# A change to a kernel

A Trainium2 kernel in Tile for eight cores. Each change is traced through the code before it is run; then its result is given, and at the end why.

## The inputs

From the reference program:

~~~python
kernel_name = 'mk_adaln_d1_jaxref_r8_6dfbe1'
~~~

The reference program's inputs, by name, type and shape, before any split over the cores:

~~~text
L0_attn_x: bfloat16 [4, 512, 128]
L0_attn_Wqkv: bfloat16 [384, 128]
L0_attn_bqkv: bfloat16 [384]
L0_attn_gq: bfloat16 [128]
L0_attn_gk: bfloat16 [128]
L0_attn_Wout: bfloat16 [128, 128]
L0_attn_bout: bfloat16 [128]
L0_attn_gout: bfloat16 [128]
L0_ffn_w_router: bfloat16 [8, 128]
L0_ffn_w_gate: bfloat16 [8, 256, 128]
L0_ffn_w_up: bfloat16 [8, 256, 128]
L0_ffn_w_down: bfloat16 [8, 128, 256]
L0_ffn_ln_gamma: bfloat16 [128]
L0_ffn_ln_beta: bfloat16 [128]
L0_c: bfloat16 [4, 128]
L0_wmod: bfloat16 [128, 768]
~~~

## The kernel

This version passes the check below.

~~~python
import numpy as np
import concourse.bass as bass
from concourse import mybir
from concourse.libnrt import (
    PhysicalAddress,
    get_dma_mask_from_physical,
    logical_to_physical_core_id,
)
from concourse.masks import make_identity
F32 = mybir.dt.float32
BF16 = mybir.dt.bfloat16
ACT = mybir.ActivationFunctionType
ALU = mybir.AluOpType
P = 128
GROUPS = [list(range(8))]
def input_shard_spec():
    return {
        "L0_attn_x": (("core_a", "core_b"), None, None),
        "L0_c": (("core_a", "core_b"), None),
    }
def _const_pack():
    eye = np.eye(P, dtype=np.float32)
    perm = np.concatenate([eye[:, 0::2], eye[:, 1::2]], axis=1)
    swap = np.concatenate([eye[:, 1::2], eye[:, 0::2]], axis=1)
    kd_head = (np.arange(P) % 64) // 4
    vd_head = np.arange(P) // 8
    mask = (kd_head[:, None] == vd_head[None, :]).astype(np.float32)
    mask16 = (kd_head[:, None] == np.arange(16)[None, :]).astype(np.float32)
    return np.concatenate([perm, swap, 0.5 * eye, mask, mask16], axis=1)
def _rope_angles():
    inv = 1.0 / (10000.0 ** (np.arange(0, 8, 2, dtype=np.float32) / 8.0))
    return np.outer(np.arange(512, dtype=np.float32), inv).astype(np.float32)
def _rope_k():
    f = _rope_angles()
    c, s = np.tile(np.cos(f), (1, 16)), np.tile(np.sin(f), (1, 16))
    t = np.concatenate([c, -s, s, c], axis=1)
    t = t.reshape(2, P, 2, 256).transpose(1, 0, 2, 3)
    return np.ascontiguousarray(t.reshape(P, 1024))
def _rope_q():
    f = _rope_angles()
    c, s = np.tile(np.cos(f), (1, 32)), np.tile(np.sin(f), (1, 32))
    s[:, :64] *= -1.0
    t = np.stack([c, s])
    t = t.reshape(2, 2, P, 2, P).transpose(1, 4, 0, 3, 2)
    return np.ascontiguousarray(t.reshape(2 * P, 512))
def kernel(tc, ins, outs):
    import ml_dtypes
    nc = tc.nc
    V, S, T, G, SP = nc.vector, nc.scalar, nc.tensor, nc.gpsimd, nc.sync
    bf = ml_dtypes.bfloat16
    cpack_d = nc.inline_tensor(_const_pack().astype(bf), name="cpack")
    ropek_d = nc.inline_tensor(_rope_k().astype(bf), name="ropek")
    ropeq_d = nc.inline_tensor(_rope_q().astype(bf), name="ropeq")
    x_d, out_d = ins["L0_attn_x"], outs[0]
    wqkv_d = ins["L0_attn_Wqkv"]
    bqkv_d = ins["L0_attn_bqkv"]
    def as_row(ap):
        return ap.rearrange("(o d) -> o d", o=1)
    def as_col(ap):
        return ap.rearrange("(p o) -> p o", o=1)
    with (
        tc.sbuf_pool(name="sb", bufs=1) as sb,
        tc.sbuf_pool(name="wk", bufs=3) as wk,
    ):
        def t_(shape, dt, name):
            return sb.tile(shape, dt, name=name)
        halfp = T.partition_id() % 2
        xs = t_([P, 4, P], BF16, "xs")
        ccol = t_([P, 1], BF16, "ccol")
        wmod = t_([P, 768], BF16, "wmod")
        wq = t_([P, 3, P], BF16, "wq")
        ident = t_([P, P], BF16, "ident")
        cp = t_([P, 528], BF16, "cp")
        perm, swap, ihalf = cp[:, 0:128], cp[:, 128:256], cp[:, 256:384]
        mask, mask16 = cp[:, 384:512], cp[:, 512:528]
        gkb = t_([P, P], BF16, "gkb")
        brow = t_([1, 256], BF16, "brow")
        cols = t_([P, 2], BF16, "cols")
        rows = t_([P, 4, P], BF16, "rows")
        wo = t_([P, P], BF16, "wo")
        wr = t_([8, P], BF16, "wr")
        ropek = t_([P, 4, 256], BF16, "ropek")
        ropeq = t_([P, 2, 256], BF16, "ropeq")
        x_o = t_([P, 2, P], BF16, "x_o")
        with nc.allow_non_contiguous_dma(reason="small vectors"):
            SP.dma_start(ccol[:], as_col(ins["L0_c"][0, :]))
            SP.dma_start(xs[:].rearrange("p (h t) d -> p h t d", h=2), x_d[0, :, :].rearrange("(h p t) d -> p h t d", h=2, p=P, t=2))
            G.dma_start(wmod[:], ins["L0_wmod"][:, :])
            make_identity(nc, ident[:])
            SP.dma_start(wq[:], wqkv_d[:, :].rearrange("(j c) d -> c j d", j=3))
            SP.dma_start(brow[:], as_row(bqkv_d[128:384]))
            SP.dma_start(gkb[:], as_row(ins["L0_attn_gk"][:]).to_broadcast([P, P]))
            SP.dma_start(cp[:], cpack_d[:, :])
            half = SP.partition_id() % 2
            SP.dma_start(ropek[:], ropek_d[:, :].rearrange("p (i c) -> p i c", i=4))
            G.dma_start(cols[:, 0:1], as_col(bqkv_d[0:128]))
            G.dma_start(cols[:, 1:2], as_col(ins["L0_attn_gq"][:]))
            SP.dma_start(ropeq[:], ropeq_d[bass.ds(half * 128, 128), :].rearrange("p (s c) -> p s c", s=2))
            SP.dma_start(x_o[:], x_d[0, bass.ds(half * 256, 256), :].rearrange("(p t) d -> p t d", t=2))
            G.dma_start(wo[:], ins["L0_attn_Wout"][:, :])
            for i, n in enumerate(["L0_attn_gout", "L0_attn_bout"]):
                G.dma_start(rows[:, i, :], as_row(ins[n][:]).to_broadcast([P, P]))
            G.dma_start(wr[:], ins["L0_ffn_w_router"][:, :])
            for i, n in enumerate(["L0_ffn_ln_gamma", "L0_ffn_ln_beta"]):
                G.dma_start(rows[:, 2 + i, :], as_row(ins[n][:]).to_broadcast([P, P]))
        epsc = t_([P, 3], F32, "epsc")
        V.memset(epsc[:, 0:1], 1e-5)
        V.memset(epsc[:, 1:2], 1.1920929e-07)
        V.memset(epsc[:, 2:3], 1.1920929e-07 * 1e-12)
        eps_ln, eps_rms, eps_q = epsc[:, 0:1], epsc[:, 1:2], epsc[:, 2:3]
        warm = t_([P, 3], F32, "warm")
        S.activation(warm[:, 0:1], eps_ln, ACT.Silu)
        wgT = t_([P, 1, 2048], BF16, "wgT")
        wuT = t_([P, 1, 2048], BF16, "wuT")
        SP.dma_start_transpose(wgT[:], ins["L0_ffn_w_gate"][:, :, :].rearrange("e f d -> (e f) d"))
        SP.dma_start_transpose(wuT[:], ins["L0_ffn_w_up"][:, :, :].rearrange("e f d -> (e f) d"))
        wdT = t_([P, 2, 1024], BF16, "wdT")
        SP.dma_start_transpose(wdT[:], ins["L0_ffn_w_down"][:, :, :].rearrange("e d f -> (e d) f"))
        onesf = t_([P, P], F32, "onesf")
        V.memset(onesf[:], 1.0)
        meanf = t_([P, P], F32, "meanf")
        V.memset(meanf[:], -1.0 / P)
        ones_row = t_([1, P], BF16, "ones_row")
        V.memset(ones_row[:], 1.0)
        ones_col = t_([P, 1], BF16, "ones_col")
        V.memset(ones_col[:], 1.0)
        gath = t_([P, 8, 256], BF16, "gath")
        V.memset(gath[:], 0.0)
        def rsqrt(out, in_, scale, eps):
            n = in_.shape[-1]
            sd = wk.tile([P, 4], F32, name="sd")
            S.activation(sd[:, 0:n], in_, ACT.Sqrt, scale=scale, bias=eps)
            V.reciprocal(out, sd[:, 0:n])
            return sd
        with tc.psum_pool(name="ps", bufs=2) as ps, tc.psum_pool(name="pk", bufs=4) as pkp:
            st = t_([P, 4, 6], F32, "st")
            mv = t_([P, 4, 2], F32, "mv")
            rs = t_([P, 4], F32, "rs")
            xn = t_([P, 4, P], BF16, "xn")
            hT = t_([P, 4, P], BF16, "hT")
            for h in range(2):
                for i in (2 * h, 2 * h + 1):
                    V.bn_stats(st[:, i, :], xs[:, i, :])
                for i in (2 * h, 2 * h + 1):
                    V.bn_aggr(mv[:, i, :], st[:, i, :])
                rsqrt(rs[:, 2 * h : 2 * h + 2], mv[:, 2 * h : 2 * h + 2, 1], 1.0, eps_ln)
            sc32 = t_([P, 1], F32, "sc32")
            S.activation(sc32[:], ccol[:, 0:1], ACT.Silu)
            sc2 = t_([P, 2], BF16, "sc2")
            V.tensor_copy(sc2[:, 0:1], sc32[:])
            V.tensor_tensor(sc2[:, 1:2], sc32[:], sc2[:, 0:1], op=ALU.subtract)
            pm = ps.tile([P, 4], F32, tag="a", name="pm")
            for j, blk in enumerate([0, 1, 3, 4]):
                for k in range(2):
                    T.matmul(pm[:, j : j + 1], lhsT=wmod[:, blk * 128 : blk * 128 + 128], rhs=sc2[:, k : k + 1], start=(k == 0), stop=(k == 1))
            mcol = t_([P, 4], F32, "mcol")
            V.tensor_copy(mcol[:], pm[:])
            mc1 = t_([P, 4], F32, "mc1")
            V.tensor_scalar(mc1[:], pm[:], 1.0, None, op0=ALU.add)
            sa, ca1, sb_, cb1 = mcol[:, 0:1], mc1[:, 1:2], mcol[:, 2:3], mc1[:, 3:4]
            wqT = t_([P, 256], BF16, "wqT")
            wkT = t_([P, 384], BF16, "wkT")
            pw = ps.tile([P, 512], F32, tag="a", name="pw")
            ev, od = ident[:, bass.ds(0, 64, step=2)], ident[:, bass.ds(1, 64, step=2)]
            for b, m in enumerate([ev, od]):
                T.matmul(pw[:, b * 64 : b * 64 + 64], lhsT=wq[:, 1, :], rhs=m, start=True, stop=True)
            T.matmul(pw[:, 128:256], lhsT=wq[:, 2, :], rhs=ident[:], start=True, stop=True)
            pw2 = ps.tile([P, 256], F32, tag="b", name="pw2")
            for b, m in enumerate([ev, od, od, ev]):
                T.matmul(pw2[:, b * 64 : 64 + b * 64], lhsT=wq[:, 0, :], rhs=m, start=True, stop=True)
            two = "p (two i) -> p two i"
            gk_p = gkb[:].rearrange("p (i two) -> p two i", two=2)
            S.activation(wkT[:, 0:128], pw[:, 0:128], ACT.Copy)
            S.activation(wkT[:, 256:384], pw[:, 128:256], ACT.Copy)
            V.tensor_tensor(wkT[:, 128:256].rearrange(two, two=2), pw[:, 0:128].rearrange(two, two=2), gk_p, op=ALU.mult)
            S.activation(wqT[:], pw2[:], ACT.Copy)
            brk = t_([1, 384], BF16, "brk")
            bk_p = brow[0:1, 0:128].rearrange("p (i two) -> p two i", two=2)
            G.tensor_copy(brk[0:1, 0:128].rearrange(two, two=2), bk_p)
            G.tensor_tensor(brk[0:1, 128:256].rearrange(two, two=2), bk_p, gk_p[0:1], op=ALU.mult)
            G.tensor_copy(brk[0:1, 256:384], brow[0:1, 128:256])
            pks = [pkp.tile([P, 384], F32, tag="k", name=f"pk{i}") for i in range(4)]
            for i in range(4):
                T.matmul(pks[i][:], lhsT=ones_row[:], rhs=brk[0:1, :], start=True, stop=False)
            ptr = ps.tile([P, 4, P], BF16, tag="a", name="ptr")
            for i in range(4):
                V.tensor_scalar(xn[:, i, :], xs[:, i, :], mv[:, i, 0:1], rs[:, i : i + 1], op0=ALU.subtract, op1=ALU.mult)
                T.transpose(ptr[:, i, :], xn[:, i, :], ident[:])
            S.activation(hT[:, 0:2, :], ptr[:, 0:2, :], ACT.Identity, bias=sa, scale=ca1)
            V.tensor_scalar(hT[:, 2:4, :], ptr[:, 2:4, :], ca1, sa, op0=ALU.mult, op1=ALU.add)
            pc = ps.tile([P, 4], F32, tag="b", name="pc")
            T.matmul(pc[:, 0:2], lhsT=perm, rhs=cols[:], start=True, stop=True)
            T.matmul(pc[:, 2:4], lhsT=swap, rhs=cols[:], start=True, stop=True)
            qc = t_([P, 4], F32, "qc")
            V.tensor_copy(qc[:], pc[:])
            ropeqg = t_([P, 2, 256], BF16, "ropeqg")
            for s in range(2):
                V.tensor_scalar(ropeqg[:, s, :], ropeq[:, s, :], qc[:, 2 * s + 1 : 2 * s + 2], None, op0=ALU.mult)
            kf = t_([P, 4, P], BF16, "kf")
            v1 = t_([P, 4, 129], BF16, "v1")
            V.memset(v1[:, :, 128:129], 1.0)
            ssq = t_([P, 4], F32, "ssq")
            junk = t_([P, P], BF16, "junk")
            rk = t_([P, 4], F32, "rk")
            prod = t_([P, 4, 256], BF16, "prod")
            su = t_([P, 4, P], BF16, "su")
            for i in range(4):
                T.matmul(pks[i][:], lhsT=hT[:, i, :], rhs=wkT[:], start=False, stop=True)
            pq = ps.tile([P, 2, 256], F32, tag="b", name="pq")
            hTf = hT[:].rearrange("p i c -> p (i c)")
            for s in range(2):
                T.matmul(pq[:, s, :], lhsT=wqT[:, s * 128 : s * 128 + 128], rhs=hTf[:, bass.ds(halfp * 256, 256)], start=True, stop=True)
            for i in range(4):
                S.activation(junk[:], pks[i][:, 0:128], ACT.Square, accum_out=ssq[:, i : i + 1])
                if i % 2 == 1:
                    rsqrt(rk[:, i - 1 : i + 1], ssq[:, i - 1 : i + 1], 1.0 / 128, eps_rms)
            for i in range(4):
                pv = prod[:, i, :].rearrange("p (s c) -> p s c", s=2)
                V.tensor_tensor(pv, pks[i][:, 128:256].unsqueeze(1).to_broadcast([P, 2, 128]), ropek[:, i, :].rearrange("p (s c) -> p s c", s=2), op=ALU.mult)
                S.activation(v1[:, i, 0:128], pks[i][:, 256:384], ACT.Copy)
                pr = prod[:, i, :].rearrange("p (s u c) -> p s u c", s=2, u=2)
                V.tensor_tensor(su[:, i, :].rearrange("p (s c) -> p s c", s=2), pr[:, :, 0, :], pr[:, :, 1, :], op=ALU.add)
                V.tensor_scalar(kf[:, i, :], su[:, i, :], 0.0, rk[:, i : i + 1], op0=ALU.max, op1=ALU.mult)
            qa = t_([P, 2, 256], BF16, "qa")
            for s in range(2):
                V.scalar_tensor_tensor(qa[:, s, :], pq[:, s, :], qc[:, 2 * s : 2 * s + 1], ropeqg[:, s, :], op0=ALU.add, op1=ALU.mult)
            sqq = t_([P, 256], BF16, "sqq")
            S.activation(sqq[:], pq[:, 0, :], ACT.Square, bias=qc[:, 0:1])
            qs = t_([P, 256], BF16, "qs")
            V.tensor_tensor(qs[:], qa[:, 0, :], qa[:, 1, :], op=ALU.add)
            qfT = t_([P, 256], BF16, "qfT")
            V.tensor_scalar(qfT[:], qs[:], 0.0, None, op0=ALU.max)
            pkv = ps.tile([P, 129], F32, tag="b", name="pkv")
            for i in range(4):
                T.matmul(pkv[:], lhsT=kf[:, i, :], rhs=v1[:, i, :], start=(i == 0), stop=(i == 3))
            pss = ps.tile([P, 2], F32, tag="a", name="pss")
            for i in range(2):
                T.matmul(pss[:, i : i + 1], lhsT=sqq[:, i * 128 : i * 128 + 128], rhs=ones_col[:], start=True, stop=True)
            eq = t_([P, 2], F32, "eq")
            S.activation(eq[:], pss[:], ACT.Sqrt, scale=1e-12 / 128, bias=eps_q)
            kvm = t_([P, 144], BF16, "kvm")
            V.tensor_scalar(kvm[:, 128:144], mask16, pkv[:, 128:129], None, op0=ALU.mult)
            V.tensor_tensor(kvm[:, 0:128], pkv[:, 0:128], mask, op=ALU.mult)
            pden = ps.tile([P, 2, 144], F32, tag="b", name="pden")
            for i in range(2):
                T.matmul(pden[:, i, :], lhsT=qfT[:, i * 128 : i * 128 + 128], rhs=kvm[:], start=True, stop=True)
            den = t_([P, 2, 16], F32, "den")
            V.tensor_tensor(den[:], pden[:, :, 128:144], eq[:].unsqueeze(2).to_broadcast([P, 2, 16]), op=ALU.add)
            rden = t_([P, 2, 16], F32, "rden")
            V.reciprocal(rden[:], den[:])
            at = t_([P, 2, P], BF16, "at")
            paT = ps.tile([P, 256], BF16, tag="a", name="paT")
            atT = t_([P, 256], BF16, "atT")
            for i in range(2):
                V.tensor_tensor(at[:, i, :].rearrange("p (h e) -> p h e", h=16), pden[:, i, 0:128].rearrange("p (h e) -> p h e", h=16), rden[:, i, :].unsqueeze(2).to_broadcast([P, 16, 8]), op=ALU.mult)
                T.transpose(paT[:, i * 128 : i * 128 + 128], at[:, i, :], ident[:])
            V.tensor_copy(atT[:], paT[:])
            pg = pkp.tile([P, 256], F32, tag="k", name="pg")
            for j, blk in enumerate([2, 5]):
                for k in range(2):
                    T.matmul(pg[:, j * 128 : j * 128 + 128], lhsT=sc2[:, k : k + 1].to_broadcast([P, P]), rhs=wmod[:, blk * 128 : blk * 128 + 128], start=(k == 0), stop=(k == 1))
            gm = t_([P, 256], F32, "gm")
            gs = t_([P, 256], F32, "gs")
            gab = t_([P, 256], F32, "gab")
            S.activation(gm[:], pg[:], ACT.Abs, scale=2.0)
            V.tensor_scalar(gs[:], pg[:], 0.0, -0.5, op0=ALU.is_ge, op1=ALU.add)
            V.scalar_tensor_tensor(gab[:, 0:128], gm[:, 0:128], 0.5, gs[:, 0:128], op0=ALU.max, op1=ALU.mult)
            gag = t_([P, P], F32, "gag")
            G.tensor_tensor(gag[:], gab[:, 0:128], rows[:, 0, :], op=ALU.mult)
            gagb = t_([1, P], F32, "gagb")
            G.tensor_tensor(gagb[:], rows[0:1, 1, :], gag[0:1, :], op=ALU.mult)
            bor = t_([1, 256], BF16, "bor")
            G.tensor_copy(bor[0:1, 0:128], rows[0:1, 1, :])
            G.tensor_copy(bor[0:1, 128:256], gagb[:])
            woT = t_([P, 256], BF16, "woT")
            pwo = pkp.tile([P, P], F32, tag="k", name="pwo")
            T.matmul(pwo[:], lhsT=wo[:], rhs=ident[:], start=True, stop=True)
            V.tensor_copy(woT[:, 0:128], pwo[:])
            V.tensor_tensor(woT[:, 128:256], pwo[:], gag[:], op=ALU.mult)
            pwr = pkp.tile([P, 8], F32, tag="k", name="pwr")
            T.matmul(pwr[:], lhsT=wr[:], rhs=ident[0:8, 0:8], start=True, stop=True)
            pgc = pkp.tile([P, 2], F32, tag="k", name="pgc")
            T.matmul(pgc[:, 0:1], lhsT=gag[0:1, :], rhs=onesf[0:1, 0:1], start=True, stop=True)
            T.matmul(pgc[:, 1:2], lhsT=gagb[0:1, :], rhs=onesf[0:1, 0:1], start=True, stop=True)
            gcol = t_([P, 2], F32, "gcol")
            V.tensor_copy(gcol[:], pgc[:])
            wrf = t_([P, 2, 8], F32, "wrf")
            V.tensor_scalar(wrf[:, 0, :], pwr[:], cb1, None, op0=ALU.mult)
            V.tensor_scalar(wrf[:, 1, :], pwr[:], sb_, None, op0=ALU.mult)
            pct = pkp.tile([P, 2, 8], F32, tag="k", name="pct")
            T.matmul(pct[:, 0, :], lhsT=meanf[:], rhs=wrf[:, 0, :], start=True, stop=True)
            T.matmul(pct[:, 1, :], lhsT=onesf[:], rhs=wrf[:, 1, :], start=True, stop=True)
            wrc = t_([P, 3, 8], F32, "wrc")
            V.tensor_tensor(wrc[:, 0, :], pct[:, 0, :], wrf[:, 0, :], op=ALU.add)
            cc12 = t_([P, 2, 8], F32, "cc12")
            V.tensor_copy(cc12[:, 0, :], pct[:, 1, :])
            G.tensor_scalar(wrc[:, 1, :], wrc[:, 0, :], gcol[:, 0:1], None, op0=ALU.mult)
            G.tensor_scalar(wrc[:, 2, :], wrc[:, 0, :], gcol[:, 1:2], None, op0=ALU.mult)
            wrh = t_([P, 2, 8], BF16, "wrh")
            wrl = t_([P, 2, 8], BF16, "wrl")
            G.tensor_copy(wrh[:], wrc[:, 0:2, :])
            G.tensor_tensor(wrl[:], wrc[:, 0:2, :], wrh[:], op=ALU.subtract)
            pc2 = pkp.tile([P, 2, 8], F32, tag="k", name="pc2")
            T.matmul(pc2[:, 0, :], lhsT=onesf[:], rhs=wrc[:, 2, :], start=True, stop=True)
            T.matmul(pc2[:, 1, :], lhsT=wo[:], rhs=wrh[:, 1, :], start=True, stop=False)
            T.matmul(pc2[:, 1, :], lhsT=wo[:], rhs=wrl[:, 1, :], start=False, stop=True)
            V.tensor_copy(cc12[:, 1, :], pc2[:, 0, :])
            woR = t_([P, 2, 8], BF16, "woR")
            V.tensor_copy(woR[:, 0, :], pc2[:, 1, :])
            V.tensor_tensor(woR[:, 1, :], pc2[:, 1, :], woR[:, 0, :], op=ALU.subtract)
            pxo = pkp.tile([P, 256], BF16, tag="k", name="pxo")
            for i in range(2):
                T.transpose(pxo[:, i * 128 : i * 128 + 128], x_o[:, i, :], ident[:])
            xoT = t_([P, 256], BF16, "xoT")
            S.activation(xoT[:], pxo[:], ACT.Copy)
            pxr = pkp.tile([P, 2, 8], F32, tag="k", name="pxr")
            for i in range(2):
                T.matmul(pxr[:, i, :], lhsT=xoT[:, i * 128 : i * 128 + 128], rhs=wrh[:, 0, :], start=True, stop=False)
                T.matmul(pxr[:, i, :], lhsT=xoT[:, i * 128 : i * 128 + 128], rhs=wrl[:, 0, :], start=False, stop=True)
            xr = t_([P, 2, 8], F32, "xr")
            V.tensor_copy(xr[:], pxr[:])
            po = [ps.tile([P, 256], F32, tag="b", name=f"po{i}") for i in range(2)]
            so = t_([P, 2], F32, "so")
            for i in range(2):
                T.matmul(po[i][:], lhsT=ones_row[:], rhs=bor[:], start=True, stop=False)
            for i in range(2):
                T.matmul(po[i][:], lhsT=atT[:, i * 128 : i * 128 + 128], rhs=woT[:], start=False, stop=True)
                S.activation(junk[:], po[i][:, 0:128], ACT.Square, accum_out=so[:, i : i + 1])
            ppr = ps.tile([P, 2, 8], F32, tag="a", name="ppr")
            for i in range(2):
                for k in range(2):
                    T.matmul(ppr[:, i, :], lhsT=atT[:, i * 128 : i * 128 + 128], rhs=woR[:, k, :], start=(k == 0), stop=(k == 1))
            rro = t_([P, 2], F32, "rro")
            rsqrt(rro[:], so[:], 1.0 / 128, eps_rms)
            lg = t_([P, 2, 8], F32, "lg")
            V.tensor_tensor(lg[:], ppr[:], cc12[:, 1:2, :].to_broadcast([P, 2, 8]), op=ALU.add)
            x2 = t_([P, 2, P], F32, "x2")
            st2 = t_([P, 2, 6], F32, "st2")
            mv2 = t_([P, 2, 2], F32, "mv2")
            for i in range(2):
                V.scalar_tensor_tensor(x2[:, i, :], po[i][:, 128:256], rro[:, i : i + 1], x_o[:, i, :], op0=ALU.mult, op1=ALU.add)
                V.bn_stats(st2[:, i, :], x2[:, i, :])
                V.bn_aggr(mv2[:, i, :], st2[:, i, :])
            rs2 = t_([P, 2], F32, "rs2")
            sd2 = rsqrt(rs2[:], mv2[:, :, 1], 1.0, eps_ln)
            S.activation(warm[:, 1:2], sd2[:, 0:1], ACT.Silu)
            for i in range(2):
                V.scalar_tensor_tensor(lg[:, i, :], lg[:, i, :], rro[:, i : i + 1], xr[:, i, :], op0=ALU.mult, op1=ALU.add)
            for i in range(2):
                V.scalar_tensor_tensor(lg[:, i, :], lg[:, i, :], rs2[:, i : i + 1], cc12[:, 0, :], op0=ALU.mult, op1=ALU.add)
            x2b = t_([P, 2, P], F32, "x2b")
            xh = t_([P, 2, P], BF16, "xh")
            ptr2 = ps.tile([P, 256], BF16, tag="a", name="ptr2")
            for i in range(2):
                V.tensor_scalar(xh[:, i, :], x2[:, i, :], mv2[:, i, 0:1], rs2[:, i : i + 1], op0=ALU.subtract, op1=ALU.mult)
                T.transpose(ptr2[:, i * 128 : i * 128 + 128], xh[:, i, :], ident[:])
            h2T = t_([P, 256], BF16, "h2T")
            V.tensor_scalar(h2T[:], ptr2[:], cb1, sb_, op0=ALU.mult, op1=ALU.add)
            G.tensor_copy(gath[:, 0, 0:16], x2[:, 0, 0:16])
            mx = t_([P, 2, 8], F32, "mx")
            sm = t_([P, 2, 1], F32, "sm")
            z = t_([P, 2, 8], F32, "z")
            th = t_([P, 2, 8], F32, "th")
            ge = t_([P, 2, 8], F32, "ge")
            rw = t_([P, 2, 8], BF16, "rw")
            for i in range(2):
                V.max(mx[:, i, :], lg[:, i, :])
            V.tensor_tensor(sm[:], mx[:, :, 0:1], mx[:, :, 1:2], op=ALU.add)
            V.scalar_tensor_tensor(z[:], lg[:], 2.0, sm[:].to_broadcast([P, 2, 8]), op0=ALU.mult, op1=ALU.subtract)
            S.activation(th[:], z[:], ACT.Tanh, scale=0.5)
            V.tensor_tensor(ge[:], lg[:], mx[:, :, 1:2].to_broadcast([P, 2, 8]), op=ALU.is_ge)
            V.scalar_tensor_tensor(rw[:], th[:], 1.0, ge[:], op0=ALU.add, op1=ALU.mult)
            V.scalar_tensor_tensor(gab[:, 128:256], gm[:, 128:256], 0.5, gs[:, 128:256], op0=ALU.max, op1=ALU.mult)
            gbg = t_([P, P], F32, "gbg")
            G.tensor_tensor(gbg[:], gab[:, 128:256], rows[:, 2, :], op=ALU.mult)
            gbb = t_([P, P], F32, "gbb")
            G.tensor_tensor(gbb[:], gab[:, 128:256], rows[:, 3, :], op=ALU.mult)
            for i in range(2):
                G.tensor_tensor(x2b[:, i, :], x2[:, i, :], gbb[:], op=ALU.add)
        with (
            tc.psum_pool(name="pe", bufs=2) as pe,
            tc.psum_pool(name="py", bufs=1) as py,
        ):
            ys = [py.tile([P, P], F32, name=f"y{i}") for i in range(2)]
            xsc = t_([P, 8, 256], BF16, "xsc")
            hh = t_([P, 8, 512], BF16, "hh")
            def gate(e):
                pg_ = pe.tile([P, 2, 256], F32, tag="g", name="pg_")
                for c in range(2):
                    T.matmul(pg_[:, c, :], lhsT=wgT[:, 0, (2 * e + c) * 128 : (2 * e + c) * 128 + 128], rhs=h2T[:], start=True, stop=True)
                sg = wk.tile([P, 512], BF16, name="sg")
                S.activation(sg[:], pg_[:], ACT.Silu)
                return sg
            def scale(q):
                prw = pe.tile([P, 2, 256], F32, tag="r", name="prw")
                for k in range(2):
                    for i in range(2):
                        T.matmul(prw[:, k, i * 128 : i * 128 + 128], lhsT=rw[:, i, 2 * q + k : 2 * q + k + 1].to_broadcast([P, P]), rhs=ihalf, start=True, stop=True)
                dst, h2b = xsc[:, 2 * q : 2 * q + 2, :], h2T[:].unsqueeze(1).to_broadcast([P, 2, 256])
                if q == 0:
                    V.tensor_tensor(dst, h2b, prw[:], op=ALU.mult)
                else:
                    rwb = wk.tile([P, 2, 256], BF16, name="rwb")
                    S.activation(rwb[:], prw[:], ACT.Copy)
                    (V if q == 1 else G).tensor_tensor(dst, h2b, rwb[:], op=ALU.mult)
            def up(e, sg):
                pu_ = pe.tile([P, 2, 256], F32, tag="u", name="pu_")
                for c in range(2):
                    T.matmul(pu_[:, c, :], lhsT=wuT[:, 0, (2 * e + c) * 128 : (2 * e + c) * 128 + 128], rhs=xsc[:, e, :], start=True, stop=True)
                V.tensor_tensor(hh[:, e, :], sg[:], pu_[:], op=ALU.mult)
            def down(e):
                for i in range(2):
                    for c in range(2):
                        T.matmul(ys[i][:], lhsT=hh[:, e, c * 256 + i * 128 : c * 256 + i * 128 + 128], rhs=wdT[:, c, e * 128 : e * 128 + 128], start=(e == 0 and c == 0), stop=(e == 7 and c == 1))
            sgs = {}
            for step in range(10):
                if step < 8:
                    sgs[step] = gate(step)
                    if step < 4:
                        scale(step)
                if 1 <= step < 9:
                    up(step - 1, sgs[step - 1])
                if step >= 2:
                    down(step - 2)
            S.activation(warm[:, 2:3], sgs[7][:, 0:1], ACT.Sqrt, scale=0.0, bias=eps_ln)
            sty = t_([P, 2, 6], F32, "sty")
            mvy = t_([P, 2, 2], F32, "mvy")
            yg = t_([P, 2, P], F32, "yg")
            rry = t_([P, 2], F32, "rry")
            mine = t_([P, 256], BF16, "mine")
            for i in range(2):
                V.bn_stats(sty[:, i, :], ys[i][:])
            for i in range(2):
                V.bn_aggr(mvy[:, i, :], sty[:, i, :])
            rsqrt(rry[:], mvy[:, :, 1], 1.0, eps_ln)
            for i in range(2):
                V.scalar_tensor_tensor(yg[:, i, :], ys[i][:], mvy[:, i, 0:1], gbg[:], op0=ALU.subtract, op1=ALU.mult)
            for i in range(2):
                V.scalar_tensor_tensor(mine[:, i * 128 : i * 128 + 128], yg[:, i, :], rry[:, i : i + 1], x2b[:, i, :], op0=ALU.mult, op1=ALU.add)
            with tc.collective(replica_groups=GROUPS, shared_outs=[gath[:]], sems=1) as cc:
                (recv,) = cc.sems
                for arm in tc.SwitchCoreId([mybir.EngineType.Pool], n=512):
                    rank = arm.logical % 8
                    base = arm.logical - rank
                    phys = [logical_to_physical_core_id(base + r, arm.node_id_4, trn_type="TRN2") for r in range(8)]
                    me = phys[rank]
                    if rank == 0:
                        cc.wait_entry_barrier(synchronizes=[gath[:]])
                        total = sum(bin(get_dma_mask_from_physical(p, me)).count("1") for p in phys[1:])
                        cc.wait_inc(recv, total, acquire=[gath[:]])
                    else:
                        pa = PhysicalAddress.from_phys(phys[0])
                        cc.remote_dma(gath[:, rank, :], mine[:], remote_sem=recv, pid=pa.pnc, routing_id=pa.rid, dma_engine_mask=get_dma_mask_from_physical(me, phys[0]))
            o_v = out_d[:, :, :].rearrange("b (h p t) d -> p (b h) (t d)", h=2, p=P, t=2)
            SP.dma_start(o_v[:, 0, :], mine[:])
            SP.dma_start(o_v[:, 1:8, :], gath[:, 1:8, :])
~~~

## The check

Each version is built for the chip and then run in the instruction-level simulator with its race detector on. The run must end, and the outputs must be finite and agree with the reference within bounds. A version can fail by a data race, a semaphore race, a deadlock, NaN or inf, wrong values, a read of memory that it has not written, or a refusal by the build. The simulator fills memory that was never written with NaN and refuses most reads of bytes that still belong to an earlier tile. Tile gives a tile its slot at its first write; tiles of one tag take their slots in the order in which the code first writes them, while other ready work may be reordered; a deadlock over slots is found when the kernel is built.

## Change 1, to the kernel above

~~~diff
--- before.py
+++ after.py
@@ -74,7 +74,7 @@
         perm, swap, ihalf = cp[:, 0:128], cp[:, 128:256], cp[:, 256:384]
         mask, mask16 = cp[:, 384:512], cp[:, 512:528]
         gkb = t_([P, P], BF16, "gkb")
-        brow = t_([1, 256], BF16, "brow")
+        brk = t_([1, 3, P], BF16, "brk")
         cols = t_([P, 2], BF16, "cols")
         rows = t_([P, 4, P], BF16, "rows")
         wo = t_([P, P], BF16, "wo")
@@ -88,16 +88,15 @@
             G.dma_start(wmod[:], ins["L0_wmod"][:, :])
             make_identity(nc, ident[:])
             SP.dma_start(wq[:], wqkv_d[:, :].rearrange("(j c) d -> c j d", j=3))
-            SP.dma_start(brow[:], as_row(bqkv_d[128:384]))
+            SP.dma_start(brk[0:1, 0:2, :], bqkv_d[128:384].rearrange("(o j c) -> o j c", o=1, j=2))
             SP.dma_start(gkb[:], as_row(ins["L0_attn_gk"][:]).to_broadcast([P, P]))
-            SP.dma_start(cp[:], cpack_d[:, :])
             half = SP.partition_id() % 2
             SP.dma_start(ropek[:], ropek_d[:, :].rearrange("p (i c) -> p i c", i=4))
-            G.dma_start(cols[:, 0:1], as_col(bqkv_d[0:128]))
-            G.dma_start(cols[:, 1:2], as_col(ins["L0_attn_gq"][:]))
+            SP.dma_start(cols[:, 0:1], as_col(bqkv_d[0:128]))
+            SP.dma_start(cols[:, 1:2], as_col(ins["L0_attn_gq"][:]))
             SP.dma_start(ropeq[:], ropeq_d[bass.ds(half * 128, 128), :].rearrange("p (s c) -> p s c", s=2))
             SP.dma_start(x_o[:], x_d[0, bass.ds(half * 256, 256), :].rearrange("(p t) d -> p t d", t=2))
-            G.dma_start(wo[:], ins["L0_attn_Wout"][:, :])
+            SP.dma_start(wo[:], ins["L0_attn_Wout"][:, :])
             for i, n in enumerate(["L0_attn_gout", "L0_attn_bout"]):
                 G.dma_start(rows[:, i, :], as_row(ins[n][:]).to_broadcast([P, P]))
             G.dma_start(wr[:], ins["L0_ffn_w_router"][:, :])
@@ -110,6 +109,7 @@
         eps_ln, eps_rms, eps_q = epsc[:, 0:1], epsc[:, 1:2], epsc[:, 2:3]
         warm = t_([P, 3], F32, "warm")
         S.activation(warm[:, 0:1], eps_ln, ACT.Silu)
+        S.dma_start(cp[:], cpack_d[:, :])
         wgT = t_([P, 1, 2048], BF16, "wgT")
         wuT = t_([P, 1, 2048], BF16, "wuT")
         SP.dma_start_transpose(wgT[:], ins["L0_ffn_w_gate"][:, :, :].rearrange("e f d -> (e f) d"))
@@ -154,48 +154,58 @@
                 for k in range(2):
                     T.matmul(pm[:, j : j + 1], lhsT=wmod[:, blk * 128 : blk * 128 + 128], rhs=sc2[:, k : k + 1], start=(k == 0), stop=(k == 1))
             mcol = t_([P, 4], F32, "mcol")
-            V.tensor_copy(mcol[:], pm[:])
+            S.activation(mcol[:], pm[:], ACT.Copy)
             mc1 = t_([P, 4], F32, "mc1")
-            V.tensor_scalar(mc1[:], pm[:], 1.0, None, op0=ALU.add)
+            G.tensor_scalar(mc1[:], mcol[:], 1.0, None, op0=ALU.add)
             sa, ca1, sb_, cb1 = mcol[:, 0:1], mc1[:, 1:2], mcol[:, 2:3], mc1[:, 3:4]
+            pg = pkp.tile([P, 256], F32, tag="k", name="pg")
+            for j, blk in enumerate([2, 5]):
+                for k in range(2):
+                    T.matmul(pg[:, j * 128 : j * 128 + 128], lhsT=sc2[:, k : k + 1].to_broadcast([P, P]), rhs=wmod[:, blk * 128 : blk * 128 + 128], start=(k == 0), stop=(k == 1))
+            gr = t_([P, 256], F32, "gr")
+            gm = t_([P, 256], F32, "gm")
+            gs = t_([P, 256], F32, "gs")
+            gab = t_([P, 256], F32, "gab")
+            S.activation(gr[:], pg[:], ACT.Copy)
+            S.activation(gm[:], pg[:], ACT.Abs, scale=2.0)
+            def gates(c):
+                G.tensor_scalar(gs[:, c], gr[:, c], 0.0, -0.5, op0=ALU.is_ge, op1=ALU.add)
+                G.tensor_scalar(gm[:, c], gm[:, c], 0.5, None, op0=ALU.max)
+                G.tensor_tensor(gab[:, c], gm[:, c], gs[:, c], op=ALU.mult)
+            gates(slice(0, 128))
+            gag = t_([P, P], F32, "gag")
+            G.tensor_tensor(gag[:], gab[:, 0:128], rows[:, 0, :], op=ALU.mult)
+            gagb = t_([1, P], F32, "gagb")
+            G.tensor_tensor(gagb[:], rows[0:1, 1, :], gag[0:1, :], op=ALU.mult)
+            bor = t_([1, 256], BF16, "bor")
+            G.tensor_copy(bor[0:1, 0:128], rows[0:1, 1, :])
+            G.tensor_copy(bor[0:1, 128:256], gagb[:])
             wqT = t_([P, 256], BF16, "wqT")
             wkT = t_([P, 384], BF16, "wkT")
-            pw = ps.tile([P, 512], F32, tag="a", name="pw")
+            pw = ps.tile([P, 256], F32, tag="a", name="pw")
             ev, od = ident[:, bass.ds(0, 64, step=2)], ident[:, bass.ds(1, 64, step=2)]
-            for b, m in enumerate([ev, od]):
-                T.matmul(pw[:, b * 64 : b * 64 + 64], lhsT=wq[:, 1, :], rhs=m, start=True, stop=True)
-            T.matmul(pw[:, 128:256], lhsT=wq[:, 2, :], rhs=ident[:], start=True, stop=True)
+            for b in range(2):
+                T.matmul(pw[:, b * 128 : b * 128 + 128], lhsT=wq[:, 1 + b, :], rhs=ident[:], start=True, stop=True)
             pw2 = ps.tile([P, 256], F32, tag="b", name="pw2")
             for b, m in enumerate([ev, od, od, ev]):
                 T.matmul(pw2[:, b * 64 : 64 + b * 64], lhsT=wq[:, 0, :], rhs=m, start=True, stop=True)
             two = "p (two i) -> p two i"
-            gk_p = gkb[:].rearrange("p (i two) -> p two i", two=2)
-            S.activation(wkT[:, 0:128], pw[:, 0:128], ACT.Copy)
-            S.activation(wkT[:, 256:384], pw[:, 128:256], ACT.Copy)
-            V.tensor_tensor(wkT[:, 128:256].rearrange(two, two=2), pw[:, 0:128].rearrange(two, two=2), gk_p, op=ALU.mult)
+            pair = "p (i two) -> p two i"
+            gk_p = gkb[:].rearrange(pair, two=2)
+            G.tensor_tensor(brk[0:1, 2, :].rearrange(two, two=2), brk[0:1, 0, :].rearrange(pair, two=2), gk_p[0:1], op=ALU.mult)
+            V.tensor_tensor(wkT[:, 128:256].rearrange(two, two=2), pw[:, 0:128].rearrange(pair, two=2), gk_p, op=ALU.mult)
+            S.activation(wkT[:].rearrange("p (j c) -> p j c", j=3)[:, 0:3:2, :], pw[:].rearrange("p (j c) -> p j c", j=2), ACT.Copy)
             S.activation(wqT[:], pw2[:], ACT.Copy)
-            brk = t_([1, 384], BF16, "brk")
-            bk_p = brow[0:1, 0:128].rearrange("p (i two) -> p two i", two=2)
-            G.tensor_copy(brk[0:1, 0:128].rearrange(two, two=2), bk_p)
-            G.tensor_tensor(brk[0:1, 128:256].rearrange(two, two=2), bk_p, gk_p[0:1], op=ALU.mult)
-            G.tensor_copy(brk[0:1, 256:384], brow[0:1, 128:256])
-            pks = [pkp.tile([P, 384], F32, tag="k", name=f"pk{i}") for i in range(4)]
-            for i in range(4):
-                T.matmul(pks[i][:], lhsT=ones_row[:], rhs=brk[0:1, :], start=True, stop=False)
-            ptr = ps.tile([P, 4, P], BF16, tag="a", name="ptr")
+            xbk = [pkp.tile([P, 4, P], F32, tag="k", name=f"pk{j}") for j in range(3)]
+            pkk, pkg, pvv = xbk
+            for t, j in ((pkg, 2), (pkk, 0), (pvv, 1)):
+                T.matmul(t[:], lhsT=ones_row[:], rhs=brk[0:1, j : j + 1, :].to_broadcast([1, 4, P]), start=True, stop=False)
+            ptr = [ps.tile([P, 2, P], BF16, tag="a", name=f"ptr{h}") for h in range(2)]
             for i in range(4):
                 V.tensor_scalar(xn[:, i, :], xs[:, i, :], mv[:, i, 0:1], rs[:, i : i + 1], op0=ALU.subtract, op1=ALU.mult)
-                T.transpose(ptr[:, i, :], xn[:, i, :], ident[:])
-            S.activation(hT[:, 0:2, :], ptr[:, 0:2, :], ACT.Identity, bias=sa, scale=ca1)
-            V.tensor_scalar(hT[:, 2:4, :], ptr[:, 2:4, :], ca1, sa, op0=ALU.mult, op1=ALU.add)
-            pc = ps.tile([P, 4], F32, tag="b", name="pc")
-            T.matmul(pc[:, 0:2], lhsT=perm, rhs=cols[:], start=True, stop=True)
-            T.matmul(pc[:, 2:4], lhsT=swap, rhs=cols[:], start=True, stop=True)
-            qc = t_([P, 4], F32, "qc")
-            V.tensor_copy(qc[:], pc[:])
-            ropeqg = t_([P, 2, 256], BF16, "ropeqg")
-            for s in range(2):
-                V.tensor_scalar(ropeqg[:, s, :], ropeq[:, s, :], qc[:, 2 * s + 1 : 2 * s + 2], None, op0=ALU.mult)
+                T.transpose(ptr[i // 2][:, i % 2, :], xn[:, i, :], ident[:])
+            S.activation(hT[:, 0:2, :], ptr[0][:], ACT.Identity, bias=sa, scale=ca1)
+            V.tensor_scalar(hT[:, 2:4, :], ptr[1][:], ca1, sa, op0=ALU.mult, op1=ALU.add)
             kf = t_([P, 4, P], BF16, "kf")
             v1 = t_([P, 4, 129], BF16, "v1")
             V.memset(v1[:, :, 128:129], 1.0)
@@ -204,32 +214,95 @@
             rk = t_([P, 4], F32, "rk")
             prod = t_([P, 4, 256], BF16, "prod")
             su = t_([P, 4, P], BF16, "su")
+            pq = [ps.tile([P, 256], F32, tag="b", name=f"pq{s}") for s in range(2)]
+            hTf = hT[:].rearrange("p i c -> p (i c)")
+            def proj(t, c, i):
+                T.matmul(t[:, i, :], lhsT=hT[:, i, :], rhs=wkT[:, c : c + 128], start=False, stop=(i == 3))
+            for h in range(2):
+                for i in (2 * h, 2 * h + 1):
+                    proj(pkg, 128, i)
+                for i in (2 * h, 2 * h + 1):
+                    proj(pkk, 0, i)
             for i in range(4):
-                T.matmul(pks[i][:], lhsT=hT[:, i, :], rhs=wkT[:], start=False, stop=True)
-            pq = ps.tile([P, 2, 256], F32, tag="b", name="pq")
-            hTf = hT[:].rearrange("p i c -> p (i c)")
+                proj(pvv, 256, i)
             for s in range(2):
-                T.matmul(pq[:, s, :], lhsT=wqT[:, s * 128 : s * 128 + 128], rhs=hTf[:, bass.ds(halfp * 256, 256)], start=True, stop=True)
-            for i in range(4):
-                S.activation(junk[:], pks[i][:, 0:128], ACT.Square, accum_out=ssq[:, i : i + 1])
-                if i % 2 == 1:
-                    rsqrt(rk[:, i - 1 : i + 1], ssq[:, i - 1 : i + 1], 1.0 / 128, eps_rms)
-            for i in range(4):
-                pv = prod[:, i, :].rearrange("p (s c) -> p s c", s=2)
-                V.tensor_tensor(pv, pks[i][:, 128:256].unsqueeze(1).to_broadcast([P, 2, 128]), ropek[:, i, :].rearrange("p (s c) -> p s c", s=2), op=ALU.mult)
-                S.activation(v1[:, i, 0:128], pks[i][:, 256:384], ACT.Copy)
-                pr = prod[:, i, :].rearrange("p (s u c) -> p s u c", s=2, u=2)
-                V.tensor_tensor(su[:, i, :].rearrange("p (s c) -> p s c", s=2), pr[:, :, 0, :], pr[:, :, 1, :], op=ALU.add)
-                V.tensor_scalar(kf[:, i, :], su[:, i, :], 0.0, rk[:, i : i + 1], op0=ALU.max, op1=ALU.mult)
+                T.matmul(pq[s][:], lhsT=wqT[:, s * 128 : s * 128 + 128], rhs=hTf[:, bass.ds(halfp * 256, 256)], start=True, stop=True)
+            for h in range(2):
+                i2 = slice(2 * h, 2 * h + 2)
+                V.tensor_tensor(prod[:, i2, :].rearrange("p i (s c) -> p i s c", s=2), pkg[:, i2, :].unsqueeze(2).to_broadcast([P, 2, 2, P]), ropek[:, i2, :].rearrange("p i (s c) -> p i s c", s=2), op=ALU.mult)
+                for i in (2 * h, 2 * h + 1):
+                    S.activation(junk[:], pkk[:, i, :], ACT.Square, accum_out=ssq[:, i : i + 1])
+                rsqrt(rk[:, i2], ssq[:, i2], 1.0 / 128, eps_rms)
+                pr = prod[:, i2, :].rearrange("p i (s u c) -> p (i s) u c", s=2, u=2)
+                V.tensor_tensor(su[:, i2, :].rearrange("p i (s c) -> p (i s) c", s=2), pr[:, :, 0, :], pr[:, :, 1, :], op=ALU.add)
+            for h in range(2):
+                for i in (2 * h, 2 * h + 1):
+                    V.tensor_scalar(kf[:, i, :], su[:, i, :], 0.0, rk[:, i : i + 1], op0=ALU.max, op1=ALU.mult)
+                S.activation(v1[:, 2 * h : 2 * h + 2, 0:128], pvv[:, 2 * h : 2 * h + 2, :], ACT.Copy)
+            pc = pkp.tile([P, 4], F32, tag="k", name="pc")
+            T.matmul(pc[:, 0:2], lhsT=perm, rhs=cols[:], start=True, stop=True)
+            T.matmul(pc[:, 2:4], lhsT=swap, rhs=cols[:], start=True, stop=True)
+            qc = t_([P, 4], F32, "qc")
+            S.activation(qc[:], pc[:], ACT.Copy)
+            ropeqg = t_([P, 2, 256], BF16, "ropeqg")
+            for s in range(2):
+                G.tensor_scalar(ropeqg[:, s, :], ropeq[:, s, :], qc[:, 2 * s + 1 : 2 * s + 2], None, op0=ALU.mult)
+            qe = t_([P, 2, 256], BF16, "qe")
+            for s in range(2):
+                S.activation(qe[:, s, :], pq[s][:], ACT.Identity, bias=qc[:, 2 * s : 2 * s + 1])
+            sqq = t_([P, 256], BF16, "sqq")
+            G.tensor_tensor(sqq[:], qe[:, 0, :], qe[:, 0, :], op=ALU.mult)
             qa = t_([P, 2, 256], BF16, "qa")
-            for s in range(2):
-                V.scalar_tensor_tensor(qa[:, s, :], pq[:, s, :], qc[:, 2 * s : 2 * s + 1], ropeqg[:, s, :], op0=ALU.add, op1=ALU.mult)
-            sqq = t_([P, 256], BF16, "sqq")
-            S.activation(sqq[:], pq[:, 0, :], ACT.Square, bias=qc[:, 0:1])
+            V.tensor_tensor(qa[:], qe[:], ropeqg[:], op=ALU.mult)
             qs = t_([P, 256], BF16, "qs")
             V.tensor_tensor(qs[:], qa[:, 0, :], qa[:, 1, :], op=ALU.add)
             qfT = t_([P, 256], BF16, "qfT")
             V.tensor_scalar(qfT[:], qs[:], 0.0, None, op0=ALU.max)
+            woT = t_([P, 256], BF16, "woT")
+            pwo = ps.tile([P, P], F32, tag="a", name="pwo")
+            T.matmul(pwo[:], lhsT=wo[:], rhs=ident[:], start=True, stop=True)
+            S.activation(woT[:, 0:128], pwo[:], ACT.Copy)
+            V.tensor_tensor(woT[:, 128:256], pwo[:], gag[:], op=ALU.mult)
+            pgc = pkp.tile([P, 16], F32, tag="k", name="pgc")
+            T.matmul(pgc[:, 0:1], lhsT=gag[0:1, :], rhs=onesf[0:1, 0:1], start=True, stop=True)
+            T.matmul(pgc[:, 1:2], lhsT=gagb[0:1, :], rhs=onesf[0:1, 0:1], start=True, stop=True)
+            T.matmul(pgc[:, 8:16], lhsT=wr[:], rhs=ident[0:8, 0:8], start=True, stop=True)
+            gcol = t_([P, 16], F32, "gcol")
+            S.activation(gcol[:], pgc[:], ACT.Copy)
+            wrf = t_([P, 2, 8], F32, "wrf")
+            G.tensor_scalar(wrf[:, 0, :], gcol[:, 8:16], cb1, None, op0=ALU.mult)
+            G.tensor_scalar(wrf[:, 1, :], gcol[:, 8:16], sb_, None, op0=ALU.mult)
+            pct = pkp.tile([P, 2, 8], F32, tag="k", name="pct")
+            T.matmul(pct[:, 0, :], lhsT=meanf[:], rhs=wrf[:, 0, :], start=True, stop=True)
+            T.matmul(pct[:, 1, :], lhsT=onesf[:], rhs=wrf[:, 1, :], start=True, stop=True)
+            cc1 = t_([P, 2, 8], F32, "cc1")
+            S.activation(cc1[:], pct[:], ACT.Copy)
+            wrc = t_([P, 3, 8], F32, "wrc")
+            G.tensor_tensor(wrc[:, 0, :], cc1[:, 0, :], wrf[:, 0, :], op=ALU.add)
+            G.tensor_scalar(wrc[:, 1, :], wrc[:, 0, :], gcol[:, 0:1], None, op0=ALU.mult)
+            G.tensor_scalar(wrc[:, 2, :], wrc[:, 0, :], gcol[:, 1:2], None, op0=ALU.mult)
+            wrh = t_([P, 2, 8], BF16, "wrh")
+            wrl = t_([P, 2, 8], BF16, "wrl")
+            G.tensor_copy(wrh[:], wrc[:, 0:2, :])
+            G.tensor_tensor(wrl[:], wrc[:, 0:2, :], wrh[:], op=ALU.subtract)
+            pxo = pkp.tile([P, 256], BF16, tag="k", name="pxo")
+            for i in range(2):
+                T.transpose(pxo[:, i * 128 : i * 128 + 128], x_o[:, i, :], ident[:])
+            xoT = t_([P, 256], BF16, "xoT")
+            S.activation(xoT[:], pxo[:], ACT.Copy)
+            pc2 = pkp.tile([P, 4, 8], F32, tag="k", name="pc2")
+            T.matmul(pc2[:, 0, :], lhsT=onesf[:], rhs=wrc[:, 2, :], start=True, stop=True)
+            T.matmul(pc2[:, 1, :], lhsT=wo[:], rhs=wrh[:, 1, :], start=True, stop=False)
+            T.matmul(pc2[:, 1, :], lhsT=wo[:], rhs=wrl[:, 1, :], start=False, stop=True)
+            for i in range(2):
+                T.matmul(pc2[:, 2 + i, :], lhsT=xoT[:, i * 128 : i * 128 + 128], rhs=wrh[:, 0, :], start=True, stop=False)
+                T.matmul(pc2[:, 2 + i, :], lhsT=xoT[:, i * 128 : i * 128 + 128], rhs=wrl[:, 0, :], start=False, stop=True)
+            rt = t_([P, 4, 8], F32, "rt")
+            S.activation(rt[:], pc2[:], ACT.Copy)
+            xr = rt[:, 2:4, :]
+            woR = t_([P, 2, 8], BF16, "woR")
+            G.tensor_copy(woR[:, 0, :], rt[:, 1, :])
+            G.tensor_tensor(woR[:, 1, :], rt[:, 1, :], woR[:, 0, :], op=ALU.subtract)
             pkv = ps.tile([P, 129], F32, tag="b", name="pkv")
             for i in range(4):
                 T.matmul(pkv[:], lhsT=kf[:, i, :], rhs=v1[:, i, :], start=(i == 0), stop=(i == 3))
@@ -255,70 +328,6 @@
                 V.tensor_tensor(at[:, i, :].rearrange("p (h e) -> p h e", h=16), pden[:, i, 0:128].rearrange("p (h e) -> p h e", h=16), rden[:, i, :].unsqueeze(2).to_broadcast([P, 16, 8]), op=ALU.mult)
                 T.transpose(paT[:, i * 128 : i * 128 + 128], at[:, i, :], ident[:])
             V.tensor_copy(atT[:], paT[:])
-            pg = pkp.tile([P, 256], F32, tag="k", name="pg")
-            for j, blk in enumerate([2, 5]):
-                for k in range(2):
-                    T.matmul(pg[:, j * 128 : j * 128 + 128], lhsT=sc2[:, k : k + 1].to_broadcast([P, P]), rhs=wmod[:, blk * 128 : blk * 128 + 128], start=(k == 0), stop=(k == 1))
-            gm = t_([P, 256], F32, "gm")
-            gs = t_([P, 256], F32, "gs")
-            gab = t_([P, 256], F32, "gab")
-            S.activation(gm[:], pg[:], ACT.Abs, scale=2.0)
-            V.tensor_scalar(gs[:], pg[:], 0.0, -0.5, op0=ALU.is_ge, op1=ALU.add)
-            V.scalar_tensor_tensor(gab[:, 0:128], gm[:, 0:128], 0.5, gs[:, 0:128], op0=ALU.max, op1=ALU.mult)
-            gag = t_([P, P], F32, "gag")
-            G.tensor_tensor(gag[:], gab[:, 0:128], rows[:, 0, :], op=ALU.mult)
-            gagb = t_([1, P], F32, "gagb")
-            G.tensor_tensor(gagb[:], rows[0:1, 1, :], gag[0:1, :], op=ALU.mult)
-            bor = t_([1, 256], BF16, "bor")
-            G.tensor_copy(bor[0:1, 0:128], rows[0:1, 1, :])
-            G.tensor_copy(bor[0:1, 128:256], gagb[:])
-            woT = t_([P, 256], BF16, "woT")
-            pwo = pkp.tile([P, P], F32, tag="k", name="pwo")
-            T.matmul(pwo[:], lhsT=wo[:], rhs=ident[:], start=True, stop=True)
-            V.tensor_copy(woT[:, 0:128], pwo[:])
-            V.tensor_tensor(woT[:, 128:256], pwo[:], gag[:], op=ALU.mult)
-            pwr = pkp.tile([P, 8], F32, tag="k", name="pwr")
-            T.matmul(pwr[:], lhsT=wr[:], rhs=ident[0:8, 0:8], start=True, stop=True)
-            pgc = pkp.tile([P, 2], F32, tag="k", name="pgc")
-            T.matmul(pgc[:, 0:1], lhsT=gag[0:1, :], rhs=onesf[0:1, 0:1], start=True, stop=True)
-            T.matmul(pgc[:, 1:2], lhsT=gagb[0:1, :], rhs=onesf[0:1, 0:1], start=True, stop=True)
-            gcol = t_([P, 2], F32, "gcol")
-            V.tensor_copy(gcol[:], pgc[:])
-            wrf = t_([P, 2, 8], F32, "wrf")
-            V.tensor_scalar(wrf[:, 0, :], pwr[:], cb1, None, op0=ALU.mult)
-            V.tensor_scalar(wrf[:, 1, :], pwr[:], sb_, None, op0=ALU.mult)
-            pct = pkp.tile([P, 2, 8], F32, tag="k", name="pct")
-            T.matmul(pct[:, 0, :], lhsT=meanf[:], rhs=wrf[:, 0, :], start=True, stop=True)
-            T.matmul(pct[:, 1, :], lhsT=onesf[:], rhs=wrf[:, 1, :], start=True, stop=True)
-            wrc = t_([P, 3, 8], F32, "wrc")
-            V.tensor_tensor(wrc[:, 0, :], pct[:, 0, :], wrf[:, 0, :], op=ALU.add)
-            cc12 = t_([P, 2, 8], F32, "cc12")
-            V.tensor_copy(cc12[:, 0, :], pct[:, 1, :])
-            G.tensor_scalar(wrc[:, 1, :], wrc[:, 0, :], gcol[:, 0:1], None, op0=ALU.mult)
-            G.tensor_scalar(wrc[:, 2, :], wrc[:, 0, :], gcol[:, 1:2], None, op0=ALU.mult)
-            wrh = t_([P, 2, 8], BF16, "wrh")
-            wrl = t_([P, 2, 8], BF16, "wrl")
-            G.tensor_copy(wrh[:], wrc[:, 0:2, :])
-            G.tensor_tensor(wrl[:], wrc[:, 0:2, :], wrh[:], op=ALU.subtract)
-            pc2 = pkp.tile([P, 2, 8], F32, tag="k", name="pc2")
-            T.matmul(pc2[:, 0, :], lhsT=onesf[:], rhs=wrc[:, 2, :], start=True, stop=True)
-            T.matmul(pc2[:, 1, :], lhsT=wo[:], rhs=wrh[:, 1, :], start=True, stop=False)
-            T.matmul(pc2[:, 1, :], lhsT=wo[:], rhs=wrl[:, 1, :], start=False, stop=True)
-            V.tensor_copy(cc12[:, 1, :], pc2[:, 0, :])
-            woR = t_([P, 2, 8], BF16, "woR")
-            V.tensor_copy(woR[:, 0, :], pc2[:, 1, :])
-            V.tensor_tensor(woR[:, 1, :], pc2[:, 1, :], woR[:, 0, :], op=ALU.subtract)
-            pxo = pkp.tile([P, 256], BF16, tag="k", name="pxo")
-            for i in range(2):
-                T.transpose(pxo[:, i * 128 : i * 128 + 128], x_o[:, i, :], ident[:])
-            xoT = t_([P, 256], BF16, "xoT")
-            S.activation(xoT[:], pxo[:], ACT.Copy)
-            pxr = pkp.tile([P, 2, 8], F32, tag="k", name="pxr")
-            for i in range(2):
-                T.matmul(pxr[:, i, :], lhsT=xoT[:, i * 128 : i * 128 + 128], rhs=wrh[:, 0, :], start=True, stop=False)
-                T.matmul(pxr[:, i, :], lhsT=xoT[:, i * 128 : i * 128 + 128], rhs=wrl[:, 0, :], start=False, stop=True)
-            xr = t_([P, 2, 8], F32, "xr")
-            V.tensor_copy(xr[:], pxr[:])
             po = [ps.tile([P, 256], F32, tag="b", name=f"po{i}") for i in range(2)]
             so = t_([P, 2], F32, "so")
             for i in range(2):
@@ -333,7 +342,7 @@
             rro = t_([P, 2], F32, "rro")
             rsqrt(rro[:], so[:], 1.0 / 128, eps_rms)
             lg = t_([P, 2, 8], F32, "lg")
-            V.tensor_tensor(lg[:], ppr[:], cc12[:, 1:2, :].to_broadcast([P, 2, 8]), op=ALU.add)
+            V.tensor_tensor(lg[:], ppr[:], rt[:, 0:1, :].to_broadcast([P, 2, 8]), op=ALU.add)
             x2 = t_([P, 2, P], F32, "x2")
             st2 = t_([P, 2, 6], F32, "st2")
             mv2 = t_([P, 2, 2], F32, "mv2")
@@ -347,7 +356,7 @@
             for i in range(2):
                 V.scalar_tensor_tensor(lg[:, i, :], lg[:, i, :], rro[:, i : i + 1], xr[:, i, :], op0=ALU.mult, op1=ALU.add)
             for i in range(2):
-                V.scalar_tensor_tensor(lg[:, i, :], lg[:, i, :], rs2[:, i : i + 1], cc12[:, 0, :], op0=ALU.mult, op1=ALU.add)
+                V.scalar_tensor_tensor(lg[:, i, :], lg[:, i, :], rs2[:, i : i + 1], cc1[:, 1, :], op0=ALU.mult, op1=ALU.add)
             x2b = t_([P, 2, P], F32, "x2b")
             xh = t_([P, 2, P], BF16, "xh")
             ptr2 = ps.tile([P, 256], BF16, tag="a", name="ptr2")
@@ -370,7 +379,7 @@
             S.activation(th[:], z[:], ACT.Tanh, scale=0.5)
             V.tensor_tensor(ge[:], lg[:], mx[:, :, 1:2].to_broadcast([P, 2, 8]), op=ALU.is_ge)
             V.scalar_tensor_tensor(rw[:], th[:], 1.0, ge[:], op0=ALU.add, op1=ALU.mult)
-            V.scalar_tensor_tensor(gab[:, 128:256], gm[:, 128:256], 0.5, gs[:, 128:256], op0=ALU.max, op1=ALU.mult)
+            gates(slice(128, 256))
             gbg = t_([P, P], F32, "gbg")
             G.tensor_tensor(gbg[:], gab[:, 128:256], rows[:, 2, :], op=ALU.mult)
             gbb = t_([P, P], F32, "gbb")
~~~

### Trace

1. Hunks in order.
- Inputs: `brow` [1,256] goes and `brk` becomes [1,3,P], loaded by DMA into rows 0 and 1. `cols` and `wo` move to the SP queue, and `cp` to the ACT queue.
- Modulation: `mcol` is copied by ScalarE, and `mc1` is made by GpSimd from `mcol`.
- Gates: `pg` (tag "k") moves ahead of the k tiles. New `gr` and helper `gates` run on GpSimd.
- QKV weights: `pw` shrinks to 256 columns, and the permutation moves to the read pattern.
- k/v tiles: three tiles [P,4,P] F32 replace four [P,384]. `ptr` becomes two tag "a" tiles.
- Projection: `proj` runs per 128-column slice. `pq` becomes two tag "b" tiles. `pc` moves to tag "k".
- q: new `qe`, and `sqq` is made by GpSimd.
- Router: `pwr` is folded into `pgc` [P,16], `gcol` becomes [P,16], `cc1` and `rt` replace `cc12` and `xr`, `pwo` moves to tag "a".
- Later readers use `rt[:, 0:1, :]`, `cc1[:, 1, :]` and `gates(slice(128, 256))`.

2. Bias rows: who fills `brk`? `SP.dma_start(brk[0:1, 0:2, :], bqkv_d[128:384]...)` fills row 0 with the k bias and row 1 with the v bias. Row 2 comes from `G.tensor_tensor(brk[0:1, 2, :].rearrange(two, two=2), brk[0:1, 0, :].rearrange(pair, two=2), gk_p[0:1], ...)`. Element (t,i) of the output takes index 2i+t of the bias and of gk, evens first then odds, as the old product did. All three rows have a writer ahead of the bias matmuls.

3. Weight layout: is `wkT` still k, permuted k times gk, v? `pw[:, 0:128]` is now plain k and `pw[:, 128:256]` is v. `wkT[:, 128:256]` at t*64+i reads `pw` column 2i+t, multiplied by gk at 2i+t. The slice `0:3:2` picks j = 0 and 2, matching the two halves of `pw`. Block 0 is now unpermuted, and its only use is the sum of squares over all 128 columns, which no permutation alters.

4. Accumulation bits: does a `start=True` in one slice clear another's? Each of `pkg`, `pkk`, `pvv` is 4*128*4 = 2048 bytes, exactly one bank. One bias matmul with `start=True` covers all 512 columns; `proj` then uses `start=False` for i = 0, 1, 2, 3 at columns 0, 128, 256, 384. The Trainium skill (PSUM page) states that a matmul without first_mm adds where the bit is set, and every bit was set by the bias matmul. `stop=(i == 3)` is set at the last slice, and last_mm has no effect on hardware per that page. The sums are right.

5. Tag "b": order `pw2`, `pq0`, `pq1`, `pkv`, `pden`, `po0`, `po1`, two slots. `pq1` waits for the `wqT` copy of `pw2`; `pkv` waits for `qe[:, 0, :]`; `pden` for `qe[:, 1, :]`. Those need `qc`, hence `pc`, whose matmuls depend only on `cp` and `cols`. No cycle.

6. Tag "a": order `pm`, `pw`, `ptr0`, `ptr1`, `pwo`, `pss`, `paT`, `ppr`, `ptr2`. `pm` has one reader, the `mcol` copy. `pwo` is released by two `woT` writes, which need `gag`, made from `pg` and `rows`; neither depends on `pss`. This closes too.

7. Tag "k": order `pg`, `pkg`, `pkk`, `pvv`, `pc`, `pgc`, `pct`, `pxo`, `pc2`, four slots. The first four take four empty banks. `pc` takes the bank of `pg` or another released one; `pg` is freed by `gr` and `gm`. `pgc` takes a bank freed by readers of `pkg`, `pkk`, `pvv` or `pc`, and none of these readers needs a later tile of the tag. Bank count is 2+2+4 = 8. No deadlock, but `pgc` necessarily lands in a bank used before.

8. Gates: `gs` = (gr>=0) - 0.5, `gm` = max(gm, 0.5) in place, `gab` is their product. Call one covers columns 0:128, call two 128:256, so the in-place max is applied once per column. All operands are SBUF, so GpSimd never meets PSUM. `gag` and `gagb` follow on the same dependencies.

9. `pgc` writes against reads. The writes are:
`T.matmul(pgc[:, 0:1], lhsT=gag[0:1, :], ...)`, column 0;
`T.matmul(pgc[:, 1:2], lhsT=gagb[0:1, :], ...)`, column 1;
`T.matmul(pgc[:, 8:16], lhsT=wr[:], ...)`, columns 8 to 15.
The read is `S.activation(gcol[:], pgc[:], ACT.Copy)`, with `gcol` [P,16], so columns 0 to 15 on 128 partitions. Who writes columns 2 to 7? No memset of `pgc` is printed, and no other matmul targets it. `start=True` clears bits over the bank and changes no data outside the output. So 6 columns, 24 bytes per partition, are read without any write by this tile.

10. Does it matter that `gcol[:, 2:8]` is never used? Later readers take `gcol[:, 0:1]`, `gcol[:, 1:2]` and `gcol[:, 8:16]`, so the values would be harmless. But the check acts on the read itself: most reads of bytes of an earlier tile are refused. By step 7 the bank held an earlier tile of the tag; if that tile were `pc`, only its 16 bytes were written over the remains of `pg`, and columns 4 to 7 still hold older data. Under every slot choice columns 2 to 7 are stale or unwritten.

11. The neighbouring full-tile copies, for comparison. `pct[:]` has both 8-column blocks written before `cc1`. `pc2[:]` has blocks 0, 1, 2, 3 written before `rt`. `pc[:]` has 0:2 and 2:4 before `qc`. `pg[:]` has both halves before `gr`. Only `pgc` has a gap.

12. Remaining values. `rt[:, 0:1, :]` is the block from `wrc[:, 2, :]`, the former `cc12[:, 1]`; `cc1[:, 1, :]` is the `onesf` product, the former `cc12[:, 0]`. `xr` is `rt[:, 2:4, :]`. In `pc2` each `start=True` clears bits only after the previous group has finished, so no sum is lost. `qe` adds the column bias before multiplying by `ropeqg`, as before with an extra bf16 rounding, and `sqq` squares `qe`.

13. Legality. `prod` and `ropek` for two i's are contiguous runs; the broadcast `pkg` pattern has three free dimensions (2, 2, 128). The vector-operand page names three 3-D patterns for a tensor_tensor without saying whether partitions count, so a small build risk stays. One PSUM input per VectorE instruction holds throughout. The moving operand of the bias matmul has 512 columns, the permitted maximum. The collective and its semaphores are untouched.

14. Weighing. Slots, accumulation, permutation and bias rows hold. The one certain fault, on every schedule, is ScalarE's copy of all 16 columns of `pgc` when columns 2 to 7 were never written by that tile. It comes before any output. A build refusal over the broadcast pattern is only possible. The forecast is a refused read of another tile's leftover bytes.

Verdict before the run: it reads memory that it has not written, or goes out of bounds (chance of passing: 5 in 100).

### Result

The version read memory that it had not written, or went out of bounds.

~~~text
concourse.bass_interp.WorkerFailure: Worker process crashed during simulation: 1 (exit code 1), 2 (exit code 1), 3 (exit code 1), 4 (exit code 1), 5 (exit code 1), 6 (exit code 1), 7 (exit code 1), 8 (exit code 1)
Worker 1 raised RuntimeError: Attempt to read data for psum tensor pgc_327 (id: 14) accessed memory that's potentially conflicting with
- pk2_243 (line 199, id: 7)
(The other workers' errors are in this exception's `raised`, and on stderr.)
~~~

## Trying a fix

Step 9 found this fault. The message's `pgc_327` is the 16-column `pgc`, whose columns 2 to 7 have no writer; `pk2_243` is `pvv`, the bank's earlier tile. One repair is a fully written tile: packing into ten columns keeps the single copy.

~~~diff
--- before.py
+++ after.py
@@ -264,13 +264,13 @@
             S.activation(woT[:, 0:128], pwo[:], ACT.Copy)
             V.tensor_tensor(woT[:, 128:256], pwo[:], gag[:], op=ALU.mult)
-            pgc = pkp.tile([P, 16], F32, tag="k", name="pgc")
+            pgc = pkp.tile([P, 10], F32, tag="k", name="pgc")
             T.matmul(pgc[:, 0:1], lhsT=gag[0:1, :], rhs=onesf[0:1, 0:1], start=True, stop=True)
             T.matmul(pgc[:, 1:2], lhsT=gagb[0:1, :], rhs=onesf[0:1, 0:1], start=True, stop=True)
-            T.matmul(pgc[:, 8:16], lhsT=wr[:], rhs=ident[0:8, 0:8], start=True, stop=True)
-            gcol = t_([P, 16], F32, "gcol")
+            T.matmul(pgc[:, 2:10], lhsT=wr[:], rhs=ident[0:8, 0:8], start=True, stop=True)
+            gcol = t_([P, 10], F32, "gcol")
             S.activation(gcol[:], pgc[:], ACT.Copy)
             wrf = t_([P, 2, 8], F32, "wrf")
-            G.tensor_scalar(wrf[:, 0, :], gcol[:, 8:16], cb1, None, op0=ALU.mult)
-            G.tensor_scalar(wrf[:, 1, :], gcol[:, 8:16], sb_, None, op0=ALU.mult)
+            G.tensor_scalar(wrf[:, 0, :], gcol[:, 2:10], cb1, None, op0=ALU.mult)
+            G.tensor_scalar(wrf[:, 1, :], gcol[:, 2:10], sb_, None, op0=ALU.mult)
             pct = pkp.tile([P, 2, 8], F32, tag="k", name="pct")
             T.matmul(pct[:, 0, :], lhsT=meanf[:], rhs=wrf[:, 0, :], start=True, stop=True)
~~~

The matmuls now write columns 0, 1 and 2 to 9, which are exactly the ten that `gcol[:]` copies. Both router products read the moved block, and columns 0 and 1 keep their readers. Tile order and bank count stay the same. The other full-tile copies have every column written. The remaining risk is a later fault that the crash hid, such as a value outside the bounds after the extra bf16 rounding of `qe`; it looks small. Chance of passing: 88 in 100.

The patched version passed the check.

The pass confirms that the copy of `pgc` no longer reads another tile's bytes and that the fault hid no second failure; the patched version was not run on a chip. The patch cures the fault, adds no order and gives up only the aligned offset 8 of the router block. Two copies of the written ranges, columns 0 to 1 and 8 to 15, would mend the copy line instead, so a fully written tile is not the only repair.

## Why change 1 failed

The check gives the deciding rule: most reads of bytes that still belong to an earlier tile are refused, whether or not the values are used. Before the change, `pgc` was [P, 2] with both columns written, and `pwr` was a separate, fully written tile. A chip would not be harmed (not run): the PSUM page says unwritten bytes keep their old data, and the leftovers reach no result.

The trace in hindsight. Step 9 decided it; steps 7 and 10 supplied the reused bank.

Step 1 is false in "New `gr` and helper `gates` run on GpSimd": `S.activation(gr[:], pg[:], ACT.Copy)` puts that copy on ScalarE, and only `gates` runs on GpSimd.

Step 5 is false in "whose matmuls depend only on `cp` and `cols`": `pc` is the fifth tile of four-slot tag "k", so they also wait for a released slot. Step 7 supplies the release, so no cycle follows.

Step 6 is false in "two `woT` writes, which need `gag`": only `woT[:, 128:256]` reads `gag`; the copy to `woT[:, 0:128]` reads `pwo` alone.

The first run reached simulation, which settles step 13's build doubt and the slot-deadlock questions. The patched version's pass bears out steps 4 and 12 on the values, `qe`'s extra rounding included.

To carry over. When small tiles are merged into one padded tile and read by a single full-tile copy, list the columns that each instruction writes and compare them with the columns read; a gap holds an earlier tile's bytes, or bytes never written. The check can refuse such a read even if nothing uses the copied values.
